# A change to a kernel

A Trainium2 kernel in Tile. Each change is traced through the code before it is run; then its result is given, and at the end why.

## The inputs

From the reference program:

~~~python
kernel_name = 'mk_flamingo_gated_d1_seqx_r8_0289f3'
~~~

The reference program's inputs, by name, type and shape:

~~~text
x: float32 [32, 64, 512]
ctx_4096: float32 [32, 64, 512]
fside_Bx32xSxS2_0: float32 [32, 32, 64, 64]
mask_BxSxS2_bk0: bool [32, 64, 64]
g_xattn: float32 [1]
g_ffn: float32 [1]
L0_xattn_Wq: float32 [512, 4096]
L0_xattn_Wk: float32 [512, 4096]
L0_xattn_Wv: float32 [512, 4096]
L0_xattn_Wo: float32 [4096, 512]
L0_ffn_weight: float32 [512, 512]
L0_ffn_bias: float32 [512]
L0_ffn_lora_A: float32 [3, 16, 512]
L0_ffn_lora_B: float32 [3, 512, 16]
L0_ffn_lora_start_indices: int32 [4]
~~~

## The kernel

This version passes the check below. Parts that the changes do not touch are left out, as marked.

~~~python
import math
from contextlib import ExitStack
import concourse.bass as bass
import concourse.tile as tile
from concourse import mybir
from concourse.masks import make_identity
from concourse._compat import with_exitstack
F32 = mybir.dt.float32
F32R = mybir.dt.float32r
I32 = mybir.dt.int32
U8 = mybir.dt.uint8
AF = mybir.ActivationFunctionType
ALU = mybir.AluOpType
AX = mybir.AxisListType
P = 128
D = 512
KT = D // P
H = 32
S = 64
NB = 32
NPH = 2
TP = NB * S // NPH
NCH = TP // 512
NT = TP // P
NPR = H // 2
# ... lines 26 to 28 left out
BROW = 63
EPS = 1e-5
BIG = 1e30
SCALE = 1.0 / math.sqrt(128.0)
X_TAGS = [f"x{i}" for i in range(7)]
# ... lines 34 to 40 stand in the diff
    const = ctx.enter_context(tc.tile_pool(name="const", bufs=1))
    slot = ctx.enter_context(tc.tile_pool(name="slot", bufs=1))
    wbp = ctx.enter_context(tc.tile_pool(name="wb", bufs=9))
    rwp = ctx.enter_context(tc.tile_pool(name="rw", bufs=1))
    wsp = ctx.enter_context(tc.tile_pool(name="ws", bufs=1))
    kqp = ctx.enter_context(tc.tile_pool(name="kq", bufs=2))
    rows = ctx.enter_context(tc.tile_pool(name="rows", bufs=2))
    st = ctx.enter_context(tc.tile_pool(name="st", bufs=2))
    dram = ctx.enter_context(tc.tile_pool(name="dram", bufs=1, space=bass.MemoryType.DRAM))
    psp = ctx.enter_context(tc.tile_pool(name="ps", bufs=8, space=PS))
    ctx.enter_context(tc.manual_schedule())
    streams = []
    def beat():
        for g in list(streams):
            if next(g, True):
                streams.remove(g)
    def drain(g):
        if g is not None and g in streams:
            streams.remove(g)
            for _ in g:
                pass
    ident = const.tile([P, P], F32, name="ident")
# ... lines 63 to 68 stand in the diff
    def psum(name, shape=(P, 512)):
        return psp.tile(list(shape), F32, tag="ps", name=name)
    def split(raw, hi, lo, eng):
        nc.scalar.copy(hi, raw)
        eng.tensor_tensor(lo, raw, hi.bitcast(F32), ALU.subtract)
    def mm3(ps, terms, start=True, stop=True):
        n = len(terms)
        i = 0
        for (ah, al), (bh, bl) in terms:
            for a, b in ((ah, bh), (ah, bl), (al, bh)):
                nc.tensor.matmul(ps, a, b, start=start and i == 0, stop=stop and i == 3 * n - 1,
                                 skip_group_check=True)
                i += 1
    def ln_moments(xt, mv, nm):
        stats = st.tile([P, 6], F32, tag="stats", name=f"stats{nm}")
        nc.vector.bn_stats(stats, xt)
        nc.vector.bn_aggr(mv, stats)
    def ln_rstd(mv, nm, out, key, bufs=3, eng=None):
        eng = eng or nc.vector
        n = mv.shape[1]
        v = st.tile([P, n], F32, tag="v", name=f"v{nm}", bufs=3)
        y = st.tile([P, n], F32, tag="y" if bufs == 3 else "yf", name=f"y{nm}", bufs=bufs)
        a = st.tile([P, n], F32, tag="a", name=f"a{nm}", bufs=3)
        eng.tensor_scalar(v, mv[:, :, 1], EPS, None, ALU.add)
        yield
        eng.tensor_scalar(y.bitcast(I32), v.bitcast(I32), -0.5, float(0x5F3759DF), ALU.mult, ALU.add)
        yield
        eng.tensor_scalar(v, v, -0.5, None, ALU.mult)
        for it in range(3):
            yield
            eng.tensor_tensor(a, y, y, ALU.mult)
            yield
            eng.tensor_tensor(a, a, v, ALU.mult)
# ... lines 102 to 104 left out
            eng.tensor_tensor(y, y, a, ALU.mult)
        out[key] = y
    def ln_apply(xn, xt, mv, y, t):
        nc.vector.tensor_scalar(xn, xt, mv[:, t, 0:1], y[:, t:t + 1], ALU.subtract, ALU.mult)
    def transposes(xn, nm):
        ps = psum(f"tp{nm}", (P, KT, P))
        for kt in range(KT):
            nc.tensor.transpose(ps[:, kt, :], xn[:, kt * P:(kt + 1) * P], ident)
        return ps
# ... lines 114 to 116 left out
        for kt in range(2):
            split(raw[kt], hi[kt], lo[kt], eng)
        return list(zip(hi, lo))
    def act_block(q, raw, tags, nm, eng):
        t = big(tags[ORDER.index(q)], [P, 2, 2, 512], F32R, f"{nm}{q}")
        return act_split(raw, [t[:, 0, kt] for kt in range(2)], [t[:, 1, kt] for kt in range(2)], eng)
    def sum_blocks(f, tags, nm, eng, out):
        b11, b21, b12, b22 = parts(f)
        t2 = [rows.tile([P, 512], F32, tag="row", name=f"{nm}t2_{kt}") for kt in range(2)]
        def sub(o, a, b):
            for kt in range(2):
                eng.tensor_tensor(o[kt], a[kt], b[kt], ALU.subtract)
# ... lines 129 to 143 left out
    def steps(todo, eng):
        def cast(k):
            if k < len(todo) and todo[k] and todo[k][0] == "split":
                nc.scalar.copy(todo[k][2](), todo[k][1])
        cast(0)
        for k, x in enumerate(todo):
            if x and x[0] == "split":
                eng.tensor_tensor(x[3](), x[1], x[2]().bitcast(F32), ALU.subtract)
            elif x and x[0] == "do":
                x[1]()
            elif x:
# ... lines 155 to 157 left out
    def turned_sums(f, nm, eng, keep):
        b11, b21, b12, b22 = parts(f)
        t1 = [rows.tile([P, 512], F32, tag="row", name=f"{nm}t1_{kt}") for kt in range(2)]
        keep.update(t1=t1)
        return steps([(t1[kt], b12[kt], b11[kt], ALU.subtract) for kt in range(2)]
                     + [(b12[kt], b22[kt], b12[kt], ALU.subtract) for kt in range(2)], eng)
    def turned_blocks(f, tags, nm, eng, keep, t4, out, bias, clear):
        b11, b21, t3, b22 = parts(f)
        t1, t2 = keep["t1"], b11
        def piece(q, r, kt):
            def tile_of(hl):
                if q not in keep:
                    keep[q] = big(tags[ORDER.index(q)], [P, 2, 2, 512], F32R, f"{nm}{q}")
# ... lines 171 to 173 left out
        def both(q, r):
            return [piece(q, r, 0), piece(q, r, 1)]
# ... lines 176 to 180 left out
    def weight_steps(raw, sums, tile_of, nm, eng, out, order):
# ... lines 182 to 186 left out
        src = {"p1": a11, "p6": s2, "p7": s3, "p5": s1, "p2": a12, "p4": a22, "p3": s4}
        made = {"s1": (s1, a21, a22, ALU.add), "s2": (s2, a22, s3, ALU.subtract),
                "s3": (s3, a11, a21, ALU.subtract), "s4": (s4, a12, s2, ALU.subtract)}
        tiles, count = {}, {}
# ... lines 191 to 195 left out
        todo = []
# ... lines 197 to 208 left out
    def fetch(kind, n, tag, pieces=1):
        raw = rwp.tile([P, 1024], F32, tag=tag, name=f"raw{kind}{n}")
        w = 1024 // pieces
        for i in range(pieces):
            sl = slice(i * w, (i + 1) * w)
            nc.sync.dma_start(out=raw[:, sl], in_={"k": wk, "q": wq, "o": wo}[kind][n % NPR][:, sl])
        raw_of[kind, n] = raw
    def pair_blocks(kind, n, eng):
# ... lines 217 to 219 left out
        tiles, ws = {}, []
        def sums():
            if not ws:
                ws.append(wsp.tile([P, 1024], F32, tag="ws", name=f"ws{kind}{n}"))
            return [ws[0][:, i * 256:(i + 1) * 256] for i in range(4)]
        def src(q):
# ... lines 226 to 228 left out
        def do(*ops):
            for q in ops:
                if q[0] == "s":
                    s1, s2, s3, s4 = sums()
                    eng.tensor_tensor(*{"s1": (s1, a21, a22, ALU.add), "s2": (s2, a22, s3, ALU.subtract),
                                        "s3": (s3, a11, a21, ALU.subtract),
                                        "s4": (s4, a12, s2, ALU.subtract)}[q])
                elif q[0] == "h":
# ... lines 237 to 239 left out
                    nc.scalar.copy(t[:, 0], src(q))
                else:
                    q = q[1:]
                    t = tiles[q]
                    eng.tensor_tensor(t[:, 1], src(q), t[:, 0].bitcast(F32), ALU.subtract)
# ... lines 245 to 247 left out
    def prep(kind, n, eng, wait=0, at=0):
        for _ in range(wait if at == 0 else 0):
            yield
        do = pair_blocks(kind, n, eng)
        for k, ops in enumerate(PREP):
# ... lines 253 to 257 left out
    def prep_plain(n, eng, only=None):
        raw = raw_of[("k", n)]
        out = wt.setdefault(("k", n), {})
        for i, a in enumerate(("a11", "a12", "a21", "a22")):
# ... lines 262 to 271 left out
    def blocks_v(p, g, rot, sums, eng, order):
        raw = [pieces(r) for r in raw_of.pop(("v", p, g))]
# ... lines 274 to 279 left out
        return weight_steps(raw, sums, lambda q, nm: big(rot[(7 * g + ORDER.index(q)) % 9], [P, 2, 1024], F32R, nm),
                             f"wv{p}_{g}", eng, out, order)
    def product(ps, q, w, a, sl, first):
# ... lines 283 to 286 left out
        mm3(ps, terms, start=first)
    def unit(w, a, sl, dst, nm, carry=()):
        def add(o, i, ps):
            nc.vector.tensor_tensor(o, ps, i, ALU.add)
        px = psum(f"px{nm}")
        product(px, "p1", w, a, sl, True)
        u = dst[0, 1]
        nc.scalar.copy(u, px)
# ... lines 295 to 297 left out
        py = psum(f"py{nm}")
# ... lines 299 to 301 left out
        pv = psum(f"pv{nm}")
        product(pv, "p7", w, a, sl, True)
        add(dst[1, 1], u, pv)
        beat()
        pz = psum(f"pz{nm}")
        product(pz, "p5", w, a, sl, True)
        add(dst[1, 1], dst[1, 1], pz)
        beat()
        product(px, "p2", w, a, sl, False)
        nc.scalar.copy(dst[0, 0], px)
        beat()
        def end():
            product(pv, "p4", w, a, sl, False)
            add(dst[1, 0], u, pv)
            beat()
            product(pz, "p3", w, a, sl, False)
            add(u, u, pz)
            beat()
        return end
    def plain_half(w, b, dst, nm, j):
        ps = [psum(f"pp{nm}_{j}_{i}") for i in range(2)]
        for d in range(2):
            for i in range(2):
                mm3(ps[i], list(zip(w[f"a{i + 1}{d + 1}"], b[d + 1, j + 1])), start=d == 0)
                if d:
                    nc.scalar.copy(dst[i, j], ps[i])
                beat()
    def k_tile(g):
        return kqp.tile([P, 2, TP], F32, tag="kq", name=f"kT{g}")
    def k_dst(kt):
        return {(i, j): kt[:, i, j * 512:(j + 1) * 512] for i in range(2) for j in range(2)}
    mv2 = const.tile([P, NPH * NT, 2], F32, name="mv2")
    tg = {}
    def load_ctx(p, f, second=0):
        for j in range(NCH):
# ... lines 337 to 342 stand in the diff
        def block(q, raw, eng=nc.vector):
            t = big(tags[ORDER.index(q)], [P, 2, 2, 512], F32R, f"{nm}{q}")
            out[q] = []
            for kt in range(2):
                split(raw[kt], t[:, 0, kt], t[:, 1, kt], eng)
                out[q].append((t[:, 0, kt], t[:, 1, kt]))
                yield
        prep_plain(g, weng, ("a11",))
        yield from block("p1", b11, weng)
        prep_plain(g, weng, ("a21",))
        yield from block("p2", b21, weng)
# ... lines 354 to 356 left out
        while not gate:
            yield
        raw_of.pop(("k", g))
        fetch("k", g + 2, "r0")
        yield
        b12t = [rwp.tile([P, 2, 512], F32R, tag=f"r{2 + i}", name=f"{nm}b12{i}") for i in range(2)]
        plain[1, 2] = []
        for kt in range(2):
            split(b12[kt], b12t[0][:, kt], b12t[1][:, kt], nc.vector)
            plain[1, 2].append((b12t[0][:, kt], b12t[1][:, kt]))
            yield
        yield from block("p3", b22)
        plain[2, 2] = out["p3"]
        for a in ("a11", "a21", "a12", "a22"):
            prep_plain(g + 1, weng, (a,))
            yield
        raw_of.pop(("k", g + 1))
# ... lines 374 to 380 stand in the diff
    fetch("k", 1, "r1")
    first = {}, {}
    for _ in first_blocks(0, f, X_TAGS, "c0", nc.vector, *first):
        pass
    for nm, src in (("x", gx), ("f", gf)):
        raw = const.tile([P, 1], F32, name=f"g{nm}r")
        nc.sync.dma_start(out=raw, in_=src.partition_broadcast(P))
# ... lines 388 to 390 left out
    def adapters():
        for nm, raw in list(tg.items()):
# ... lines 393 to 411 left out
        nc.sync.dma_start(out=sti, in_=starts.partition_broadcast(P))
# ... lines 413 to 427 left out
        nc.vector.tensor_scalar(amask, cnt, target, lastrow, ALU.is_equal, ALU.add)
        yield
    adapt = adapters()
    carry = []
    def x_load(p, t, nm):
# ... lines 433 to 441 stand in the diff
        for _ in g:
            yield
            for _ in range(k - 1):
                yield
    def key_blocks(p):
        def none(*ops):
            pass
        prev, nxt = none, pair_blocks("k", p * NPR + 2, nc.gpsimd)
        nxt("hp1")
        for n in range(2, NPR + 1):
# ... lines 452 to 458 left out
            if 2 < n and n + 1 < NPR:
                fetch("k", p * NPR + n + 1, f"r{(n + 1) % 2}")
            cur("s3", "hp7")
            yield
            for ops in (("s2", "lp7", "hp6"), ("s1", "lp6", "hp5"), ("s4", "lp5", "hp2"), ("lp2",)):
                cur(*ops)
                if ops[0] == "lp2" and n + 1 < NPR:
                    nxt = pair_blocks("k", p * NPR + n + 1, nc.gpsimd)
# ... lines 467 to 470 left out
    def x_stats(p):
        mv = st.tile([P, NT, 2], F32, tag="mv", name=f"mv{p}", bufs=1)
        xt = x_load(p, 0, "xs")
        for t in range(NT):
            nx = x_load(p, t + 1, "xs") if t + 1 < NT else None
            for _ in range(3):
                yield
            ln_moments(xt, mv[:, t, :], f"x{p}_{t}")
            xt = nx
# ... lines 480 to 498 stand in the diff
        nc.sync.dma_start(out=m8, in_=mask[p])
        for _ in range(4):
            yield
        mf = rows.tile([P, NT, S], F32, tag="row", name=f"mf{p}")
        nc.vector.tensor_copy(mf.rearrange("p a b -> p (a b)"), m8)
        yield
        rv = const.tile([P, NT], F32, tag=f"rv{p}", name=f"rv{p}")
        nc.vector.tensor_reduce(rv, mf, AX.X, ALU.max)
        nc.vector.tensor_scalar(rv, rv, tg["x"], None, ALU.mult)
        yield
        madd = const.tile([P, NT, S], F32, tag="madd", name=f"madd{p}")
        nc.vector.tensor_scalar(madd, mf, -1.0, BIG, ALU.add, ALU.mult)
        masks[p] = madd, rv
    def acc_stats(p, acc):
        for t in range(NT):
            ln_moments(acc[t], mv2[:, p * NT + t, :], f"r{p}_{t}")
            yield
    def acc_rstd(p):
        for c in range(p * NCH, (p + 1) * NCH):
            yield from ln_rstd(mv2[:, c * 4:(c + 1) * 4, :], f"f{c}", rstd, c, 5)
            yield
    def stage_a(p, first, fc, res, rot, more, enter, kt0):
        xc, plain = first
        f = None
        for n in range(NPR):
            g = p * NPR + n
            if n == 0:
                sums = sum_blocks(fc, res, f"c{p}", nc.vector, xc)
                streams.append(sums)
            if n == 1:
                keys = key_blocks(p)
                streams.append(keys)
            if n == 3:
                f = [big(f"f{j}", [P, KT, 512], F32, f"xf{p}_{j}") for j in range(2)]
                t7 = big(rot[7], [P, 2, 1024], F32, f"wvr{p}_0a")
                t8 = big(rot[8], [P, 2, 1024], F32, f"wvr{p}_0b")
                fetch_v(p, 0, [t7[:, 0], t7[:, 1], t8[:, 0], t8[:, 1]])
                if more:
                    streams.append(paced(more, 2))
                xstat = x_stats(p)
                streams.append(xstat)
            if n == 5:
# ... lines 541 to 550 stand in the diff
                for i in range(2):
                    nc.sync.dma_start(out=kd[p][n][:, i, :], in_=kt[:, i, :])
            if n < 2:
                for j in range(1 if kt is kt0 else 0, 2):
                    plain_half(w, plain, k_dst(kt), f"k{g}", j)
                store()
            else:
# ... lines 558 to 571 stand in the diff
                t4 = pieces(rwp.tile([P, 1024], F32, tag="r1", name=f"x{p}t4"))
                fetch("q", p * NPR, "r0")
                bias = enter()
                streams.append(turned_blocks(f, [rot[(7 * NG + i) % 9] for i in range(7)], f"x{p}", nc.gpsimd, keep,
                                             t4, xq, bias, enter))
            for t in range(4):
                if t == 1:
                    if g + 1 < NG:
                        raw = [rwp.tile([P, 1024], F32, tag=f"r{i}", name=f"wvr{p}_{g + 1}_{i}") for i in range(4)]
                        fetch_v(p, g + 1, raw)
                        streams.append(blocks_v(p, g + 1, rot, None, nc.gpsimd, V_ORDER))
                    if g == NG - 2:
                        keep = {}
                        streams.append(turned_sums(f, f"x{p}", nc.gpsimd, keep))
                if t == 2 and g == NG - 1:
                    streams.append(prep("q", p * NPR, nc.gpsimd))
                vt = kqp.tile([P, 4, 512], F32, tag="kq", name=f"vt{p}_{g}_{t}")
                dst = {(i, j): vt[:, i * 2 + j, :] for i in range(2) for j in range(2)}
                after = unit(wt["v", p, g], xc, slice(t * P, (t + 1) * P), dst, f"v{p}_{g}_{t}", tuple(carry))
# ... lines 591 to 596 left out
        return xq
    def attention(p, res, rest):
        b = {}
        def load_k(n):
            b["k", n] = big(res[1 + n % 2], [P, 2, TP], F32, f"kB{p}_{n}")
            nc.sync.dma_start(out=b["k", n], in_=kd[p][n])
        def load_v(n):
            b["v", n] = big(res[3], [P, NT, 256], F32, f"v{p}_{n}")
            nc.sync.dma_start(out=b["v", n], in_=vd[p][n // 2][:, :, n % 2 * 256:(n % 2 + 1) * 256])
        def load_bias(n):
            for i in range(2):
                nc.sync.dma_start(out=sm[n % 2][:, i].rearrange("p a b -> p (a b)"), in_=bias[p, 2 * n + i])
        def bias_mask(n):
            for _ in range(4):
                yield
            for i in range(2):
                t = sm[n % 2][:, i]
                nc.gpsimd.tensor_tensor(t, t, masks[p][0], ALU.add)
                yield
        def bias_add(i):
# ... lines 617 to 636 stand in the diff
            cl = big(rest[1], [P, 2, TP], F32R, f"cl{p}")
            acc_t = [big(res[5 + i], [P, 4, 512], F32, f"acc{p}_{i}") for i in range(2)]
            acc.extend(acc_t[t // 4][:, t % 4, :] for t in range(NT))
# ... lines 640 to 647 stand in the diff
                for h in range(2):
                    tok = slice(t * P + h * S, t * P + (h + 1) * S)
                    nc.tensor.matmul(ps[h * S:(h + 1) * S, t, :], qT[:, i, tok], kT[:, i, tok], start=True, stop=True)
            s = sm[n % 2][:, i]
            nc.vector.scalar_tensor_tensor(s, ps, SCALE, s, ALU.mult, ALU.add)
            mx = st.tile([P, NT], F32, tag="mx", name=f"mx{p}_{n}_{i}")
# ... lines 654 to 660 stand in the diff
        def normed(n, wait):
            for _ in range(wait):
                yield
            for i in range(2):
                t = sm[n % 2][:, i]
                r = st.tile([P, NT], F32, tag="r", name=f"r{p}_{n}_{i}")
                nc.vector.tensor_reduce(r, t, AX.X, ALU.add)
                nc.vector.reciprocal(r, r)
# ... lines 669 to 692 stand in the diff
        def pv(n, cs=(0, 1)):
            drain(b["s", n])
            for c in cs:
                for i in range(2):
# ... lines 697 to 703 stand in the diff
                    beat()
            if cs[-1] == 1 and n + 1 < NPR:
                load_v(n + 1)
                if ("n", n + 1) in b:
                    drain(b["n", n + 1])
                    b["s", n + 1] = turned(n + 1)
                    next(b["s", n + 1])
                    next(b["s", n + 1])
# ... lines 712 to 718 stand in the diff
                split(raw[:, sl], t[:, 0, sl], t[:, 1, sl], nc.gpsimd)
                yield
            if n + 1 < NPR:
                fetch("o", p * NPR + n + 1, "r1")
        def oproj(n, ts=range(NT), beside=None):
            drain(ob.get(n))
            w = b["o", n]
            for t in ts:
                ps = psum(f"pa{p}_{n}_{t}")
                sl = slice(t * P, (t + 1) * P)
                mm3(ps, [((ch[:, i, sl], cl[:, i, sl]),
                          (w[:, 0, i * 512:(i + 1) * 512], w[:, 1, i * 512:(i + 1) * 512])) for i in range(2)])
                nc.vector.tensor_tensor(acc[t], ps, acc[t], ALU.add)
                if n == NPR - 1 and p < NPH - 1:
                    nc.sync.dma_start(out=x1d[t * P:(t + 1) * P, :], in_=acc[t])
                beat()
                if beside:
                    beside(t)
        ob, qT = {}, {}
# ... lines 738 to 744 stand in the diff
                streams.append(qb[n])
            def q_unit(n):
                g = p * NPR + n
# ... lines 748 to 770 stand in the diff
                for n in ns:
                    for i in range(2):
                        scores(n, i, qT[n], b["k", n])
# ... lines 774 to 797 stand in the diff
                q_unit(a)
                start_o(a - 2)
                pv(a - 2)
                q_unit(a + 1)
                oproj(a - 2)
# ... lines 803 to 823 stand in the diff
            last(lambda t: oproj(n, range(t, t + 1)), acc)
        return enter, run
    act, low, ffn_w, acc1, x1t = {}, {}, {}, [], {}
# ... lines 827 to 833 stand in the diff
        x1t[c] = big(f"f{c}", [P, 4, D], F32, f"x1t{c}")
# ... lines 835 to 845 stand in the diff
        br = raw[:, 0:512]
        nc.gpsimd.memset(br, 0.0)
        nc.sync.dma_start(out=ar, in_=la.rearrange("k p r -> p k r"))
        nc.sync.dma_start(out=br[0:NL * R, :], in_=lb)
        nc.sync.dma_start(out=br[64:64 + NL * R, :], in_=lb)
        nc.sync.dma_start(out=br[BROW:BROW + 1, :], in_=bffn.unsqueeze(0))
        a2 = wbp.tile([P, KT, P], F32R, tag="wb", name="a2")
        nc.gpsimd.memset(a2.bitcast(F32), 0.0)
        ffn_w.update(ar=ar, br=br, a2=a2)
    def ffn_weights(tags):
        wf = [big(tags[i], [P, KT, 512], F32R, f"wf{i}") for i in range(2)]
        ffn_w.update(wf=wf, tags=tags)
# ... lines 858 to 864 stand in the diff
        nc.scalar.copy(b2[1][64:P, :], br[64:P, :])
        nc.gpsimd.tensor_tensor(b2[1][0:64, :], br[0:64, :], b2[0][0:64, :].bitcast(F32), ALU.subtract)
        nc.scalar.copy(a2[:, :, 0:NL * R], ar)
        nc.gpsimd.tensor_tensor(a2[:, :, 64:64 + NL * R], ar, a2[:, :, 0:NL * R].bitcast(F32), ALU.subtract)
        ffn_w["xn"] = big(tags[6], [P, 4, D], F32, "xn")
# ... lines 870 to 872 left out
    def ffn_norm(c, t):
        mv = mv2[:, c * 4:(c + 1) * 4, :]
        if t == 0:
            act[c] = [big(ffn_w["tags"][2 + 2 * (c % 2) + i], [P, KT, 512], F32R, f"fa{c}_{i}") for i in range(2)]
        ln_apply(ffn_w["xn"][:, t, :], x1_row(c, t), mv, rstd[c], t)
    def ffn_tile(c, t):
        hi, lo = act[c]
        ps = transposes(ffn_w["xn"][:, t, :], f"f{c}_{t}")
        h = hi[:, :, t * P:(t + 1) * P]
        nc.scalar.copy(h, ps)
        nc.vector.tensor_tensor(lo[:, :, t * P:(t + 1) * P], ps, h.bitcast(F32), ALU.subtract)
    def ffn_lora(c):
        hi, lo = act[c]
        a2 = ffn_w["a2"]
        ps = psum(f"pt{c}")
        for kt in range(KT):
            nc.tensor.matmul(ps, a2[:, kt, :], hi[:, kt, :], start=kt == 0, stop=False)
            nc.tensor.matmul(ps, a2[:, kt, :], lo[:, kt, :], start=False, stop=kt == KT - 1)
        tm = frow(f"tm{c}").rearrange("p (a b) -> p a b", b=S)
        nc.vector.scalar_tensor_tensor(
            tm, ps.rearrange("p (a b) -> p a b", b=S), lastrow,
            amask[:, c * 8:(c + 1) * 8].unsqueeze(2).to_broadcast([P, 8, S]), ALU.add, ALU.mult)
        tt = kqp.tile([P, 2, 512], F32R, tag="kq", name=f"thl{c}")
        tm = tm.rearrange("p a b -> p (a b)")
        nc.scalar.copy(tt[:, 0], tm)
        nc.vector.tensor_tensor(tt[64:P, 1], tm[0:64], tt[0:64, 0].bitcast(F32), ALU.subtract)
        nc.scalar.copy(tt[0:64, 1], tm[0:64])
        low[c] = tt[:, 0], tt[:, 1]
    def ffn_out(c, t):
        hi, lo = act[c]
        wf = ffn_w["wf"]
        sl = slice(t * P, (t + 1) * P)
        ps = psum(f"pf{c}_{t}")
        mm3(ps, [((hi[:, kt, sl], lo[:, kt, sl]), (wf[0][:, kt, :], wf[1][:, kt, :])) for kt in range(KT)], stop=False)
        for i in range(2):
            nc.tensor.matmul(ps, low[c][i][:, sl], ffn_w["b2"][i], start=False, stop=i == 1, skip_group_check=True)
        xt = x1_row(c, t)
        ot = frow(f"ot{c}_{t}")
        w = D // 2 if c * 4 + t == NPH * NT - 1 else D
        for d in range(0, D, w):
            nc.vector.scalar_tensor_tensor(ot[:, d:d + w], ps[:, d:d + w], tg["f"], xt[:, d:d + w], ALU.mult, ALU.add)
            nc.sync.dma_start(out=out[c * 4 + t][:, d:d + w], in_=ot[:, d:d + w])
        beat()
    def ffn_chunk(c, beside=lambda t: None, first=True):
        more = c + 1 < NPH * NCH
# ... lines 918 to 920 left out
        for t in range(4):
            if more:
                ffn_tile(c + 1, t)
# ... lines 924 to 926 left out
            beside(t)
    rot, res = Y_TAGS, X_TAGS
    more = kt0 = None
    for p in range(NPH):
        qt = [rot[(7 * NG + i) % 9] for i in range(7)]
        rest = [t for t in rot if t not in qt]
        enter, run = attention(p, res, rest)
        xq = stage_a(p, first, f, res, rot, more, enter, kt0)
        if p < NPH - 1:
            f, gate = [], []
            first = {}, {}
# ... lines 938 to 944 stand in the diff
                streams.append(fb)
            def fill():
                nonlocal kt0
                g = (p + 1) * NPR
                kt0 = k_tile(g)
# ... lines 950 to 971 stand in the diff
                drain(weights)
                ffn_chunk(0, first=False)
            def last(o, acc):
                acc1.extend(acc)
                def moments(t):
                    ln_moments(acc[t], mv2[:, p * NT + t, :], f"r{p}_{t}")
                def rstd_of(c):
                    for _ in ln_rstd(mv2[:, c * 4:(c + 1) * 4, :], f"f{c}", rstd, c, 5, nc.gpsimd):
                        pass
                def rest_of(t):
# ... lines 982 to 984 left out
                    if t == 1:
                        rstd_of(NPH * NCH - 1)
                    if t == 3:
                        ffn_norm(3, 0)
                for t in range(NT):
                    o(t)
                    if t < 4:
                        moments(t)
                    if t == 3:
                        rstd_of(NPH * NCH - 2)
# ... lines 995 to 1001 stand in the diff
           L0_ffn_lora_start_indices):
    import numpy as np
    import concourse.bacc as bacc
    from concourse.bass_utils import run_bass_kernel_spmd
    A = np.asarray
    C = np.ascontiguousarray
    ntok = NB * S
    def pairs(w):
# ... lines 1010 to 1015 stand in the diff
        "mask": C(A(mask_BxSxS2_bk0).reshape(NPH, NT, 2, S, S).transpose(0, 2, 3, 1, 4).reshape(NPH, P, NT * S)),
        "gx": A(g_xattn),
        "gf": A(g_ffn),
        "wq": pairs(L0_xattn_Wq),
        "wk": pairs(L0_xattn_Wk),
        "wv": C(A(L0_xattn_Wv).reshape(2, 2, P, NG, 2, 512).transpose(3, 4, 0, 2, 1, 5).reshape(NG, 4, P, 1024)),
        "wo": C(A(L0_xattn_Wo).reshape(NPR, 2, P, D).transpose(0, 2, 1, 3).reshape(NPR, P, 1024)),
        "wffn": C(A(L0_ffn_weight).T.reshape(KT, P, D)),
        "bffn": A(L0_ffn_bias),
        "la": C(A(L0_ffn_lora_A).reshape(NL * R, D).T.reshape(KT, P, NL * R)),
        "lb": C(A(L0_ffn_lora_B).transpose(0, 2, 1).reshape(NL * R, D)),
        "starts": A(L0_ffn_lora_start_indices),
    }
    nc = bacc.Bacc("TRN2", target_bir_lowering=False, num_devices=1)
    args = [nc.dram_tensor(n, a.shape, mybir.dt.from_np(a.dtype), kind="ExternalInput").ap()
            for n, a in arrays.items()]
    args.append(nc.dram_tensor("out", (ntok // P, P, D), F32, kind="ExternalOutput").ap())
    with tile.TileContext(nc) as tc:
        flamingo_block(tc, *args)
    r = run_bass_kernel_spmd(nc, [arrays], core_ids=[0])
    return r.results[0]["out"].reshape(NB, S, D)
~~~

## The check

Each version is built for the chip and then run in the instruction-level simulator with its race detector on. The run must end, and the outputs must be finite and agree with the reference within bounds. A version can fail by a data race, a semaphore race, a deadlock, NaN or inf, wrong values, a read of memory that it has not written, or a refusal by the build. The simulator fills memory that was never written with NaN and refuses most reads of bytes that still belong to an earlier tile. Tile gives a tile its slot at its first write; tiles of one tag take their slots in the order in which the code first writes them, while other ready work may be reordered; a deadlock over slots is found when the kernel is built.

## Change 1, to the kernel above

~~~diff
--- before.py
+++ after.py
@@ -34,7 +34,7 @@
 Y_TAGS = [f"y{i}" for i in range(7)] + ["z0", "z1"]
 ORDER = ("p1", "p6", "p7", "p5", "p2", "p4", "p3")
 @with_exitstack
-def flamingo_block(ctx: ExitStack, tc: tile.TileContext, x, ctxT, bias, mask, gx, gf,
+def flamingo_block(ctx: ExitStack, tc: tile.TileContext, x, xT, ctxT, bias, mask, gx, gf,
                    wq, wk, wv, wo, wffn, bffn, la, lb, starts, out):
     nc = tc.nc
     PS = bass.MemoryType.PSUM
@@ -63,6 +63,7 @@
     make_identity(nc, ident)
     x1d = dram.tile([NT * P, D], F32, name="x1d")
     kd = [[dram.tile([P, 2, TP], F32, name=f"kd{p}_{n}") for n in range(NPR)] for p in range(NPH)]
+    lnd = [dram.tile([2, NT, P], F32, name=f"lnd{p}") for p in range(NPH)]
     vd = [[dram.tile([P, NT, 512], F32, name=f"vd{p}_{g}") for g in range(2 * NG)] for p in range(NPH)]
     def big(tag, shape, dt, name):
         return slot.tile(shape, dt, tag=tag, name=name)
@@ -337,6 +338,7 @@
             for kt in range(KT):
                 eng = nc.scalar if j == 0 and kt < second else nc.sync
                 eng.dma_start(out=f[j][:, kt, :], in_=ctxT[p * NCH + j, kt])
+                yield
     def first_blocks(p, f, tags, nm, weng, out, plain, gate=(True,)):
         g = p * NPR
         b11, b21, b12, b22 = parts(f)
@@ -374,7 +376,8 @@
         fetch("k", g + 3, "r1")
     f = [big(f"f{j}", [P, KT, 512], F32, f"c0_{j}") for j in range(2)]
     fetch("k", 0, "r0", 4)
-    load_ctx(0, f, 2)
+    for _ in load_ctx(0, f, 2):
+        pass
     warm = psum("warm")
     for i in range(8):
         nc.tensor.matmul(warm[:, :P], ident, ident, start=True, stop=True)
@@ -433,9 +436,6 @@
         xt = rows.tile([P, D], F32, tag="row", name=f"{nm}{p}_{t}")
         nc.sync.dma_start(out=xt, in_=x[p * NT + t])
         return xt
-    def x_turn(xt, f, p, t):
-        ps = transposes(xt, f"x{p}_{t}")
-        nc.scalar.copy(f[t // 4][:, :, (t % 4) * P:(t % 4 + 1) * P], ps)
     V_ORDER = [None] * 5 + ("s3 s3 p1 p1 s2 s2 s1 p6 p6 s1 p7 p7 s4 p5 p5 p2 p2 s4 p4 p4 p3 p3").split()
     K_ORDER = "s3 s3 p1 p1 s2 s2 s1 s1 p6 p6 p5 p5 p7 p7 p2 p2 s4 s4 p4 p4 p3 p3".split()
     def paced(g, k):
@@ -480,19 +480,26 @@
         yield
         mvx[p] = mv
         yield from ln_rstd(mv, f"x{p}", rx, p)
-    def x_turns(p, f):
+    def x_spread(p):
         mv, y = mvx[p], rx[p]
-        xt = x_load(p, 0, "xt")
-        for t in range(NT):
-            nx = x_load(p, t + 1, "xt") if t + 1 < NT else None
-            for _ in range(2):
-                yield
-            ln_apply(xt, xt, mv, y, t)
+        m, mt = [st.tile([P, 4, NT], F32, tag=f"m{i}", name=f"m{i}{p}", bufs=1) for i in range(2)]
+        for i in range(4):
+            nc.vector.tensor_copy(m[:, i], y if i % 2 else mv[:, :, 0])
+        nc.vector.transpose(mt.rearrange("p a b -> p (a b)"), m.rearrange("p a b -> p (a b)"))
+        for i in range(4):
+            nc.sync.dma_start(out=lnd[p].rearrange("s t (b q) -> b (s t) q", b=4)[i],
+                              in_=mt[i * 32:i * 32 + 2 * NT].rearrange("p a b -> p (a b)"))
+    def x_norm(p, f):
+        for j in range(NCH):
+            row = [rows.tile([P, 512], F32, tag="row", name=f"ln{p}_{j}_{i}") for i in range(2)]
+            for i in range(2):
+                nc.sync.dma_start(out=row[i], in_=lnd[p][i].rearrange("t q -> (t q)")[j * 512:(j + 1) * 512].partition_broadcast(P))
             for _ in range(3):
                 yield
-            x_turn(xt, f, p, t)
-            xt = nx
-            yield
+            for op, r in ((ALU.subtract, row[0]), (ALU.mult, row[1])):
+                for kt in range(KT):
+                    nc.vector.tensor_tensor(f[j][:, kt, :], f[j][:, kt, :], r, op)
+                    yield
     masks = {}
     def mask_stream(p):
         m8 = st.tile([P, 512], U8, tag="m8", name=f"m8{p}", bufs=1)
@@ -541,10 +548,12 @@
                 vsum = [None] + [rwp.tile([P, 1024], F32, tag=f"r{2 + i}", name=f"vs{p}_0_{i}") for i in range(2)] + [None]
                 v0 = paced(blocks_v(p, 0, rot, vsum, nc.vector, K_ORDER), 3)
                 streams.append(v0)
-            if n == 9:
+            if 6 <= n < 6 + KT:
+                for j in range(NCH):
+                    nc.sync.dma_start(out=f[j][:, n - 6, :], in_=xT[p * NCH + j, n - 6])
+            if n == 10:
                 drain(xstat)
-                xturn = x_turns(p, f)
-                streams.append(xturn)
+                x_spread(p)
             kt = kt0 if n == 0 and kt0 else k_tile(g)
             w = wt[("k", g)]
             def store(kt=kt, n=n):
@@ -558,14 +567,16 @@
                 if n == 2:
                     drain(sums)
                 carry[:] = [unit(w, xc, None, k_dst(kt), f"k{g}", tuple(carry)), store]
-        drain(xturn)
         drain(v0)
+        xnorm = paced(x_norm(p, f), 2)
+        streams.append(xnorm)
         xq = {}
         for g in range(NG):
-            if g == 1:
+            if g == 1 and p:
+                streams.append(acc_rstd(p - 1))
+            if g == 2:
+                drain(xnorm)
                 streams.append(mask_stream(p))
-                if p:
-                    streams.append(acc_rstd(p - 1))
                 if p == 0:
                     streams.append(adapt)
             if g == NG - 1:
@@ -617,20 +628,20 @@
             t = sm[0][:, i]
             nc.gpsimd.tensor_tensor(t, t, masks[p][0], ALU.add)
         def enter():
-            nonlocal pt, sm
+            nonlocal sm
             if not sm:
                 sm = [rwp.tile([P, 2, NT, S], F32, tag=f"r{2 + i}", name=f"sm{p}_{i}") for i in range(2)]
                 load_bias(0)
                 return bias_add
-            if not pt:
-                pt = big(res[0], [P, 2, NT, P], F32, f"pt{p}")
-                nc.vector.memset(pt, 0.0)
+            if not pts:
+                pts.append(big(res[0], [P, 2, NT, P], F32, f"pt{p}"))
+                nc.vector.memset(pts[0], 0.0)
                 return
             fetch("q", p * NPR + 1, "r0")
             load_k(0)
+            load_v(0)
             load_bias(1)
             load_k(1)
-            load_v(0)
         def enter_late():
             nonlocal acc_t, ch, cl
             ch = big(rest[0], [P, 2, TP], F32R, f"ch{p}")
@@ -640,8 +651,8 @@
             fetch("o", p * NPR, "r1")
             for t in range(NT):
                 nc.sync.dma_start(out=acc[t], in_=x[p * NT + t])
-        pt = acc_t = sm = ch = cl = None
-        acc = []
+        acc_t = sm = ch = cl = None
+        acc, pts = [], []
         def scores(n, i, qT, kT):
             ps = psum(f"ps{p}_{n}_{i}", (P, NT, S))
             for t in range(NT):
@@ -654,7 +665,10 @@
             nc.vector.tensor_reduce(mx, s, AX.X, ALU.max)
             nc.gpsimd.tensor_tensor(s, s, mx.unsqueeze(2).to_broadcast([P, NT, S]), ALU.subtract)
             beat()
-            streams.append(exped(s))
+            if n:
+                streams.append(exped(s))
+            else:
+                nc.scalar.activation(s, s, AF.Exp)
         def exped(s):
             nc.scalar.activation(s, s, AF.Exp)
             yield
@@ -669,24 +683,73 @@
                 nc.vector.tensor_tensor(r, r, masks[p][1], ALU.mult)
                 nc.gpsimd.tensor_tensor(t, t, r.unsqueeze(2).to_broadcast([P, NT, S]), ALU.mult)
                 yield
+        quads = [(h, qi, ki) for h in range(2) for qi in range(2) for ki in range(2)]
+        def copy(f, n, i, of, h, qi, ki):
+            src = slice(h * 64 + qi * 32, h * 64 + qi * 32 + 32)
+            dst = slice(h * 64 + ki * 32, h * 64 + ki * 32 + 32)
+            f(pts[n > NPR - 2][dst, i, :, src], of[src, :, ki * 32:(ki + 1) * 32])
+        def turn(tp, n, i):
+            nc.vector.transpose(tp.rearrange("p a b -> p (a b)"), sm[n % 2][:, i].rearrange("p a b -> p (a b)"))
         def turned(n, pace=(1, 2, 2, 3, 2, 2, 2, 2)):
             tp = []
             for i in range(2):
                 tp.append(rows.tile([P, NT, S], F32, tag="row", name=f"tp{p}_{n}_{i}"))
-                nc.vector.transpose(tp[i].rearrange("p a b -> p (a b)"), sm[n % 2][:, i].rearrange("p a b -> p (a b)"))
+                turn(tp[i], n, i)
                 yield
             if n + 2 < NPR:
                 load_bias(n + 2)
                 b["m", n + 2] = bias_mask(n + 2)
                 streams.append(b["m", n + 2])
-            todo = [(i, h, qi, ki) for i in range(2) for h in range(2) for qi in range(2) for ki in range(2)]
+            todo = [(i, q) for i in range(2) for q in quads]
             for k in pace:
-                for i, h, qi, ki in todo[:k]:
-                    src = slice(h * 64 + qi * 32, h * 64 + qi * 32 + 32)
-                    dst = slice(h * 64 + ki * 32, h * 64 + ki * 32 + 32)
-                    nc.scalar.copy(pt[dst, i, :, src], tp[i][src, :, ki * 32:(ki + 1) * 32])
+                for i, q in todo[:k]:
+                    copy(nc.scalar.copy, n, i, tp[i], *q)
                 del todo[:k]
                 yield
+        def first_turned():
+            n = 0
+            tp = rows.tile([P, NT, S], F32, tag="row", name=f"tp{p}_{n}")
+            turn(tp, n, 0)
+            yield
+            for k, q in enumerate(quads):
+                copy(nc.scalar.copy, n, 0, tp, *q)
+                copy(nc.vector.transpose, n, 1, sm[0][:, 1], *q)
+                if k % 3 == 2:
+                    yield
+            load_bias(2)
+            b["m", 2] = bias_mask(2)
+            streams.append(b["m", 2])
+        def last_turned():
+            n = NPR - 2
+            z = kqp.tile([P, 2, NT, S], F32, tag="kq", name=f"tz{p}")
+            tp = [rows.tile([P, NT, S], F32, tag="row", name=f"tp{p}_{n}_{i}") for i in range(2)]
+            pts.append(big(res[1], [P, 2, NT, P], F32, f"pz{p}"))
+            yield
+            yield from normed(n, 0)
+            for i, _ in enumerate(normed(n + 1, 0)):
+                turn(tp[i], n, i)
+                yield
+            todo = [(n, i, q) for i in range(2) for q in quads]
+            def copies(k):
+                for m, i, q in todo[:k]:
+                    copy(nc.scalar.copy, m, i, tp[i] if m == n else z[:, i], *q)
+                del todo[:k]
+            for i in range(2):
+                turn(z[:, i], n + 1, i)
+                copies(3)
+                yield
+            for h in range(2):
+                nc.vector.memset(pts[1][h * S:(h + 1) * S, :, :, (1 - h) * S:(2 - h) * S], 0.0)
+                copies(3)
+                yield
+            copies(4)
+            def rest():
+                todo.extend((n + 1, i, q) for i in range(2) for q in quads)
+                while todo:
+                    copies(4)
+                    yield
+            b["s", n + 1] = rest()
+            streams.append(b["s", n + 1])
         def both(*gs):
             for g in gs:
                 yield from g
@@ -697,7 +760,7 @@
                     ps = psum(f"po{p}_{n}_{i}_{c}")
                     for t in range(4):
                         nc.tensor.matmul(ps[:, t * P:(t + 1) * P], b["v", n][:, c * 4 + t, i * P:(i + 1) * P],
-                                         pt[:, i, c * 4 + t, :], start=True, stop=True)
+                                         pts[n > NPR - 2][:, i, c * 4 + t, :], start=True, stop=True)
                     sl = slice(c * 512, (c + 1) * 512)
                     nc.scalar.copy(ch[:, i, sl], ps)
                     nc.vector.tensor_tensor(cl[:, i, sl], ps, ch[:, i, sl].bitcast(F32), ALU.subtract)
@@ -712,7 +775,7 @@
                     streams.append(b["s", n + 1])
         def prep_o(n):
             raw = raw_of.pop(("o", p * NPR + n))
-            t = big(res[4] if n < NPR - 1 else res[1], [P, 2, 1024], F32R, f"wo{p}_{n}")
+            t = big(res[4] if n < NPR - 1 else res[2], [P, 2, 1024], F32R, f"wo{p}_{n}")
             b["o", n] = t
             for i in range(2):
                 sl = slice(i * 512, (i + 1) * 512)
@@ -738,7 +801,7 @@
         def start_o(n):
             ob[n] = prep_o(n)
             streams.append(ob[n])
-        def run(xq, prefetch, before_last, last_unit, fill, last, between=None):
+        def run(xq, prefetch, before_last, last_unit, fill, freed, last, between=None):
             qb = {}
             def start_q(n, *a):
                 qb[n] = prep("q", p * NPR + n, *a)
@@ -748,23 +811,20 @@
                 drain(qb.get(n))
                 if n == 0:
                     start_q(1, nc.vector, 2)
-                elif n == 1:
-                    fetch("q", g + 1, "r0")
-                    start_q(2, nc.gpsimd, 3)
                 elif n == NPR - 1:
                     before_last()
                 elif n % 2:
+                    fetch("q", g + 1, "r0")
+                else:
                     start_q(n + 1, nc.gpsimd)
-                else:
-                    fetch("q", g + 1, "r0")
                 qT[n] = kqp.tile([P, 2, TP], F32, tag="kq", name=f"qT{g}")
                 end = unit(wt[("q", g)], xq, None, k_dst(qT[n]), f"q{g}", tuple(carry))
                 carry.clear()
                 end()
-                if 1 < n < NPR - 1 and n % 2 == 0:
-                    start_q(n + 1, nc.gpsimd)
                 if n == NPR - 1:
                     last_unit()
+                elif n % 2 and n > 1:
+                    start_q(n + 1, nc.gpsimd)
             def score(*ns):
                 for n in ns:
                     drain(b.get(("m", n)))
@@ -774,24 +834,36 @@
                 for n in ns:
                     if n + 2 < NPR:
                         load_k(n + 2)
-                for k, n in enumerate(ns):
-                    b["n", n] = normed(n, 1 + 4 * k)
-                    if k or n == NPR - 1:
-                        streams.append(b["n", n])
-                    else:
-                        b["s", n] = both(b.pop(("n", n)), turned(n))
-                        streams.append(b["s", n])
+                n = ns[0]
+                if n == 0:
+                    b["s", n] = both(normed(n, 0), first_turned())
+                elif n == NPR - 2:
+                    b["s", n] = last_turned()
+                else:
+                    b["s", n] = both(normed(n, 1), turned(n))
+                streams.append(b["s", n])
+                if 1 < n < NPR - 2:
+                    b["n", n + 1] = normed(n + 1, 5)
+                    streams.append(b["n", n + 1])
             q_unit(0)
             enter_late()
-            start_o(0)
             b["m", 1] = bias_mask(1)
             score(0)
             streams.append(b["m", 1])
+            start_o(0)
             q_unit(1)
+            pv(0)
+            start_q(2, nc.gpsimd)
+            score(1)
+            oproj(0)
+            drain(qb[2])
+            fetch("q", p * NPR + 3, "r0")
             q_unit(2)
-            pv(0)
-            score(1, 2)
-            for a in range(3, NPR - 1, 2):
+            start_o(1)
+            pv(1)
+            q_unit(3)
+            score(2, 3)
+            for a in range(4, NPR, 2):
                 drain(qb[a])
                 fetch("q", p * NPR + a + 1, "r0")
                 oproj(a - 3)
@@ -803,21 +875,20 @@
                 start_o(a - 1)
                 pv(a - 1)
                 score(a, a + 1)
-                if a == NPR - 5:
-                    prefetch()
+                if a == NPR - 8:
+                    streams.append(paced(prefetch(), 4))
             n = NPR - 1
-            oproj(n - 3)
-            q_unit(n)
-            start_o(n - 2)
-            pv(n - 2)
-            score(n)
-            oproj(n - 2, beside=between)
+            oproj(n - 2, range(4), between)
+            fill()
+            oproj(n - 2, range(4, 6))
             start_o(n - 1)
-            pv(n - 1)
-            fill()
-            drain(ob[n - 1])
+            pv(n - 1, (0,))
+            oproj(n - 2, range(6, NT))
+            pv(n - 1, (1,))
             start_o(n)
             oproj(n - 1, range(4))
+            drain(ob[n])
+            freed()
             pv(n, (0,))
             oproj(n - 1, range(4, NT))
             pv(n, (1,))
@@ -827,7 +898,7 @@
     rk = [0]
     def frow(nm):
         rk[0] += 1
-        return rwp.tile([P, 512], F32, tag=("r0", "r2", "r3")[rk[0] % 3], name=nm)
+        return rwp.tile([P, 512], F32, tag=("r2", "r0", "r3" if rk[0] > 5 else "r2")[rk[0] % 3], name=nm)
     def x1_row(c, t):
         return acc1[(c % NCH) * 4 + t] if c // NCH == NPH - 1 else x1t[c][:, t, :]
     def x1_load(c):
@@ -835,11 +906,13 @@
         for t in range(4):
             r = c * 4 + t
             nc.sync.dma_start(out=x1t[c][:, t, :], in_=x1d[r * P:(r + 1) * P, :])
+            yield
     def ffn_fetch():
         ffn_w["raw"] = big("f1", [P, KT, 512], F32, "wfr")
         for kt in range(KT):
             nc.sync.dma_start(out=ffn_w["raw"][:, kt, :], in_=wffn[kt])
-        x1_load(0)
+            yield
+        yield from x1_load(0)
     def ffn_rows():
         raw = rwp.tile([P, 1024], F32, tag="r0", name="abr")
         ar = raw[:, 512:512 + KT * NL * R].rearrange("p (k r) -> p k r", k=KT)
@@ -858,7 +931,7 @@
         for kt in range(KT):
             split(ffn_w["raw"][:, kt, :], wf[0][:, kt, :], wf[1][:, kt, :], nc.gpsimd)
             yield
-        x1_load(1)
+        streams.append(paced(x1_load(1), 2))
         ar, br, a2 = ffn_w["ar"], ffn_w["br"], ffn_w["a2"]
         b2 = ffn_w["b2"] = [wbp.tile([P, 512], F32R, tag="wb", name=f"b2{i}") for i in range(2)]
         nc.scalar.copy(b2[0], br)
@@ -938,7 +1011,7 @@
             fb = first_blocks(p + 1, f, qt, f"c{p + 1}", nc.gpsimd, *first, gate)
             def prefetch():
                 f.extend([big(f"f{j}", [P, KT, 512], F32, f"c{p + 1}_{j}") for j in range(2)])
-                load_ctx(p + 1, f)
+                yield from load_ctx(p + 1, f)
             def before_last():
                 fetch("k", (p + 1) * NPR, "r0")
             def last_unit():
@@ -950,22 +1023,22 @@
                 while (2, 1) not in first[1]:
                     next(fb)
                 plain_half(wt["k", g], first[1], k_dst(kt0), f"k{g}", 0)
+            def freed():
+                fetch("k", (p + 1) * NPR + 1, "r1")
+                gate.append(True)
             def last(o, acc):
                 nonlocal more
-                fetch("k", (p + 1) * NPR + 1, "r1")
-                gate.append(True)
                 for t in range(NT):
                     o(t)
                 drain(fb)
                 more = acc_stats(p, acc)
-            run(xq, prefetch, before_last, last_unit, fill, last)
+            run(xq, prefetch, before_last, last_unit, fill, freed, last)
         else:
             weights = ffn_weights(qt)
             def last_unit():
                 streams.append(weights)
             def between(t):
-                if 1 <= t < 5:
-                    ffn_tile(0, t - 1)
+                ffn_tile(0, t)
                 if t == 2:
                     ffn_norm(1, 0)
             def fill():
@@ -995,7 +1068,7 @@
                 ffn_chunk(1, rest_of)
                 ffn_chunk(2, first=False)
                 ffn_chunk(3)
-            run(xq, ffn_fetch, ffn_rows, last_unit, fill, last, between)
+            run(xq, ffn_fetch, ffn_rows, last_unit, fill, lambda: None, last, between)
         res, rot = qt, res + rest
 def kernel(x, ctx_4096, fside_Bx32xSxS2_0, mask_BxSxS2_bk0, g_xattn, g_ffn, L0_xattn_Wq, L0_xattn_Wk,
            L0_xattn_Wv, L0_xattn_Wo, L0_ffn_weight, L0_ffn_bias, L0_ffn_lora_A, L0_ffn_lora_B,
@@ -1010,6 +1083,7 @@
         return C(A(w).reshape(2, 2, P, NPR, 2, P).transpose(3, 2, 4, 0, 1, 5).reshape(NPR, P, 1024))
     arrays = {
         "x": C(A(x).reshape(ntok // P, P, D)),
+        "xT": C(A(x).reshape(NPH * NCH, 512, KT, P).transpose(0, 2, 3, 1)),
         "ctxT": C(A(ctx_4096).reshape(NPH * NCH, 512, KT, P).transpose(0, 2, 3, 1)),
         "bias": C(A(fside_Bx32xSxS2_0).reshape(NPH, NT, 2, H, S, S).transpose(0, 3, 2, 4, 1, 5)
                   .reshape(NPH, H, P, NT * S)),
~~~

### Trace

1. The diff, hunk by hunk.
 - New input `xT` and DRAM tiles `lnd[p]` of [2, 8, 128].
 - `load_ctx`, `x1_load` and `ffn_fetch` become generators.
 - `x_turn`/`x_turns` give way to `x_spread` (st tags m0, m1; `lnd`) and `x_norm` (tag row; f0, f1).
 - In stage_a, xT loads go at n=6..9, the spread at n=10, and mask and adapters move to g==2.
 - Attention: a `pts` list (res[0], then res[1]), `load_v(0)` earlier, a direct exp for n=0.
 - New `first_turned` and `last_turned` (kq tile z, two row tiles); wo15 moves to res[2].
 - `run` is re-ordered: `fill` comes before `pv(14)`, and `freed` is added.
 - `frow` tags become r2/r0/r3 with a limit on `rk`. `x1_load(1)` becomes a paced stream. `between` runs tiles at t=0..3.

2. Constants. TP = 32*64/2 = 1024, NT = 8, NCH = 2, NPR = 16, KT = 4. `wv` reshapes 4096 columns to (NG, 2, 512), so NG = 4.

3. `x_spread`. `m` is [128, 4, 8], 32 columns, with mean at even i and rstd at odd i. The Trainium skill's vector page says the DVE transpose works on 32x32 blocks, so `mt[b*32 + i*8 + t, q] = m[b*32 + q, i, t]`. Rows 0..15 of each block are 8 means and then 8 rstds. The destination `"s t (b q) -> b (s t) q"` at index b is [16, 32], and (s t) merges with stride 128. Both sides match, and all 128 partitions of `m` are written by the four copies.

4. `x_norm`. `lnd[p][i]` flattened gives token t*128+q; the 512 tokens of half j are broadcast. `xT` reshapes to (4, 512, 4, 128) and transposes to (4, 4, 128, 512), so `f[j][:, kt, :]` holds feature by token. The loads at n = 6..9 cover kt 0..3 for both j. Is f free by n=6? `sum_blocks`, which reads the old f, is drained at n==2. Writers precede readers.

5. Row tag, 2 slots. `x_stats` is drained at n==10, `x_norm` at g==2. Mask's `mf` is first written on its fifth call. `turned_sums` is appended at g==2, t==1 and holds two rows until `turned_blocks`. Could `mf` come after both? Three beats of a unit are printed, `end` through carry adds two, and more may be hidden; mask also stands ahead of `turned_sums` in the list. Call 5 thus falls within unit t=0, before t1. The adapters' lines are left out.

6. Prefetch. It starts after score(8, 9), paced by 4, with 8 yields: about 32 beats. Iteration a=10 alone has two oproj (16), two pv (8), score (4) and two units with at least 5 beats each. All loads are issued before `fb` or `weights` is added at q_unit(15).

7. `x1_load(1)`. Added on the fifth call of `weights`; after last_unit come oproj(12) 8 beats, pv(13) 4, score 4. The four paced loads are issued by about beat 12, before `ffn_norm(1, 0)` in `between(2)`.

8. `first_turned`. The exp for n=0 is issued directly, then `normed(0, 0)`. The ScalarE copies of i=0 and the 32x32 DVE transposes of i=1 write the same eight quadrant places that the old copies wrote; the zeros come from `memset(pts[0])`. `load_bias(2)` follows all readers of sm[0].

9. `last_turned` storage. pz on res[1] replaces k14, whose scores are already issued; the two memsets cover the off-diagonal halves and the copies the diagonal ones. wo15 on res[2] replaces k15, also finished. These close.

10. Tags r2 and r3 at the end of phase 1. `sm[0]` is tag r2 and `sm[1]` tag r3, in `rwp` with bufs=1. Head pair 14 uses sm[0], and 15 uses sm[1]. Does `frow` take r2 before the last read of sm[0] has been issued?
 The new tuple is `("r2", "r0", "r3" if rk[0] > 5 else "r2")[rk[0] % 3]`. rk=1 gives r0, rk=2 gives r2, rk=3 gives r2, rk=4 gives r0, rk=5 gives r2. In chunk 0, `ffn_lora` takes `tm0` and `ffn_out` takes `ot0_t`, so an r2 tile comes up no later than the second frow. Even if `ot0_0` were first, it would take r0 and tm0 would have had to precede it, because `ffn_out` reads `low[c]`, which `ffn_lora` sets. So tm0 is rk=1 and ot0_0 is rk=2, tag r2.

11. Calls of `last_turned` up to that point. `score(14, 15)` appends it after the four beats inside `scores`. Nothing else follows in the a=14 iteration. Then `oproj(n - 2, range(4), between)` gives one beat per t, four in all. `ffn_tile` and `ffn_norm` in `between` contain no beat. By hand:
 - call 1: create z, tp, pz; yield.
 - call 2: `normed(14)` i=0; yield.
 - call 3: `normed(14)` i=1; yield.
 - call 4: `normed(15)` i=0, then `turn(tp[0], 14, 0)`; yield.
 - call 5 would issue `normed(15)` i=1 and `turn(tp[1], 14, 1)`, which reads `sm[0][:, 1]`.
 - calls 6, 7: `turn(z[:, i], 15, i)`, reading sm[1].
 Only four calls have been made when `fill()` begins.

12. Does `fill` advance the stream? It does `drain(weights)`, which iterates only that generator, then `ffn_chunk(0, first=False)`. In the chunk, `ffn_tile`, `ffn_norm` and `ffn_lora` have no beat, and `ffn_out` beats only after it has written `ot` and issued its DMA. Lines 918-920 and 924-926 are left out; what the chunk must contain there is the lora, the norm of the next row and `ffn_out`. A hidden beat there would be the only escape. The explicit drain of `b["s", 14]` is in `pv(n - 1, (0,))`, after `fill`.

13. Consequence. `ot0_0` is first written by a VectorE `scalar_tensor_tensor` into r2, so it must wait for the release of sm[0]. That release depends on `turn(tp[1], 14, 1)`, a VectorE transpose placed later in the code under `manual_schedule`. ScalarE and VectorE queues are strict FIFO in the Trainium skill's PSUM page, so the transpose cannot pass the waiting write. The wait is a cycle. In the old order `pv(n - 1)` stood before `fill()` and drained that stream first; the move removed that.

14. Remaining: kq slots. `thl0` is written before z, taking qT14's slot; z takes qT15's. No cycle. `freed` in phase 0 fetches k1 into r1 after `drain(ob[15])`, whose reads of raw o15 are issued. z and `kt0` likewise take the two kq slots in turn.

15. Weighing. The layer-norm rewrite, masks and prefetch hold on the printed lines. The r2 slot is short by one beat on every schedule: four calls made, five required. The forecast is a slot deadlock found at build, with the unprinted ffn_chunk lines the only doubt.

Verdict before the run: it deadlocks (chance of passing: 14 in 100).

### Result

The version deadlocked.

~~~text
DeadlockException: Deadlock detected!
Tile ot0_0_13944 (needed by I-13945, InstTensorScalarPtr from kernel.py::986) is waiting for a slot of tag 'r2' of pool 'rw' (bufs=1); all of that tag's slots are held by sm1_0_9577.
If the tiles on a line above must be live at the same time, raise bufs= for their tag or give some of them another tag.
  line 1107, in kernel: with tile.TileContext(nc) as tc:
~~~

## Trying a fix

Steps 10 to 13 found this: `ot0_0` is the second `frow`, tag r2, and `sm1_0` is phase 1's `sm[0]`, held for `turn(tp[1], 14, 1)` in call five. The repair issues that call before `fill()`; one explicit `next` supplies it and keeps the new order.

~~~diff
--- before.py
+++ after.py
@@ -880,4 +880,5 @@
             n = NPR - 1
             oproj(n - 2, range(4), between)
+            next(b["s", n - 1])
             fill()
             oproj(n - 2, range(4, 6))
~~~

The fifth call issues the last normalisation of pair 15 and the last read of `sm[0]`, so r2 can be released before `ot0_0`. `sm[1]` is read by calls six and seven, during the first two beats of `ffn_out`; r3 first comes up at rk=8, after them. Phase 0 gets the same extra call, whose two row tiles are already due. The left-out lines of `ffn_chunk` and numerical faults that the build hid remain the risk. Chance of passing: 81 in 100.

The patched version passed the check.

The pass confirms that one more advance of `last_turned()` before `fill()` breaks the slot cycle, and that no later fault of this change stops the check; the patched version was not run on a chip. The patch cures the fault. It gives up no part of the change, though phase 0, which takes no `frow` there, makes the same early call. The margin is exact: call five and no further is guaranteed.

## Why change 1 failed

The deciding rule comes from how slots work: a first write waits for the last use of the tile that holds the slot. When all slots of the tag are held, that wait is harmless if the use can still run, and a cycle if the use cannot run before the waiting write, as when `manual_schedule` keeps it behind that write on the same engine. Here both are VectorE instructions. Before the change, pair 14 was scored with pair 13, and `pv(n - 2)` made `turned(14)` and advanced it twice, which issued both transposes of `sm[0]`; `pv(n - 1)` then did the same for pair 15 and `sm[1]`, still ahead of `fill()`. The change scores 14 and 15 together, leaves their transposes to the paced `last_turned()`, and moves `fill()` ahead of the drain of that stream.

On a chip. The build stops while the instructions are being ordered, so no program exists and nothing reaches a chip.

The trace in hindsight. The trace reached the real cause. Step 11 decided it with its count of calls, and step 10 named the tag and the tile that were short. The last sentence of step 13 is wrong about the old order: the last read of `sm[0]` did not depend on the drain in `pv(n - 1)`, because the two `next` calls in `pv(n - 2)` had already issued it. Step 12 rested on left-out lines of `ffn_chunk`; the result settles that no hidden beat there rescued the slot. Step 5 rested on left-out beats of `unit` and on the adapters' lines; the pass of the patched version shows no fault there. Step 9's storage and step 14's kq slots likewise stood in that run.

To carry over. When a call is moved ahead of the drain of a paced stream, count how often the stream has been advanced by then, and compare that with the call that issues its last use of each tile whose slot the moved call must take over.
